# Deeper lag between the chunk logits and the chunk output matmuls in phase 2, the low-half subtraction moved to GpSimd, and the step schedule shifted to match

A Trainium2 kernel in raw Bass, reviewed for correctness before it was run.

## The reference

~~~python
import numpy as np
import jax
import jax.numpy as jnp
def _softmax(x, axis=-1):
    return jax.nn.softmax(x, axis=axis)
def _gelu(x):
    return jax.nn.gelu(x, approximate=True)
def _silu(x):
    return jax.nn.silu(x)
def _sigmoid(x):
    return jax.nn.sigmoid(x)
def _layernorm(x, axis=-1, eps=1e-05):
    m = jnp.mean(x, axis=axis, keepdims=True)
    v = jnp.var(x, axis=axis, keepdims=True)
    return (x - m) / jnp.sqrt(v + eps)
def _scatter_add(tgt, idx, src, axis=0):
    return tgt.at[idx].add(src)
def _segment_sum(src, seg, n):
    return jax.ops.segment_sum(src, seg, n)
kernel_name = 'mk_recurrent_d2_jaxref_r8_a2907b'
def setup_inputs(seed: int=0):
    np.random.seed(seed)
    _w = jnp.asarray
    def _L0_attn_setup():
        import jax, jax.numpy as jnp
        import numpy as np
        HIDDEN = 128
        B, S = (8, 256)
        key = jax.random.key(seed)
        k_in, k_w, k_b = jax.random.split(key, 3)
        inputs = jax.random.normal(k_in, (B, S, HIDDEN), dtype=jnp.float32)
        Wq = jax.random.normal(k_w, (HIDDEN, HIDDEN), dtype=jnp.float32) / np.sqrt(HIDDEN)
        bq = jax.random.normal(k_b, (HIDDEN,), dtype=jnp.float32) * 0.01
        return {'inputs': inputs, 'Wq': Wq, 'bq': bq}
    _L0_attn_in = _L0_attn_setup()
    def _L0_ffn_setup():
        import jax, jax.numpy as jnp
        import numpy as np
        T, Z, D_DIM = (8, 256, 128)
        N_EXP, P_SLOT, H = (64, 32, 128)
        LN_EPS = 1e-05
        key = jax.random.key(seed)
        k = jax.random.split(key, 5)
        s = 0.02
        return {'x': jax.random.normal(k[0], (T, Z, D_DIM), dtype=jnp.float32), 'phi_w': jax.random.normal(k[1], (N_EXP * P_SLOT, D_DIM), dtype=jnp.float32) * s, 'phi_b': jax.random.normal(k[2], (N_EXP * P_SLOT,), dtype=jnp.float32) * s, 'expert_w': jax.random.normal(k[3], (N_EXP, D_DIM, H), dtype=jnp.float32) * s, 'expert_b': jax.random.normal(k[4], (N_EXP, H), dtype=jnp.float32) * s}
    _L0_ffn_in = _L0_ffn_setup()
    def _L1_attn_setup():
        import jax, jax.numpy as jnp
        import numpy as np
        B, S, D = (4, 512, 128)
        H = D
        C = 8.0
        def _rmsnorm(x, w, eps=1e-06):
            xf = x.astype(jnp.float32)
            norm = xf * jax.lax.rsqrt(jnp.mean(xf * xf, axis=-1, keepdims=True) + eps)
            return (norm * w).astype(x.dtype)
        key = jax.random.key(seed)
        ks = jax.random.split(key, 8)
        s = 1.0 / np.sqrt(D)
        x = jax.random.normal(ks[0], (B, S, D), dtype=jnp.float32)
        W_in = jax.random.normal(ks[1], (H, D), dtype=jnp.float32) * s
        W_ig = jax.random.normal(ks[2], (H, D), dtype=jnp.float32) * s
        b_ig = jnp.zeros((H,), dtype=jnp.float32)
        W_rg = jax.random.normal(ks[3], (H, D), dtype=jnp.float32) * s
        b_rg = jnp.zeros((H,), dtype=jnp.float32)
        lam = jax.random.uniform(ks[4], (H,), dtype=jnp.float32, minval=4.0, maxval=9.0)
        W_out = jax.random.normal(ks[5], (D, H), dtype=jnp.float32) * (1.0 / np.sqrt(H))
        h0 = jnp.zeros((1, 1, H), dtype=jnp.float32)
        norm_w = jnp.ones((H,), dtype=jnp.float32)
        return {'x': x, 'W_in': W_in, 'W_ig': W_ig, 'b_ig': b_ig, 'W_rg': W_rg, 'b_rg': b_rg, 'lam': lam, 'W_out': W_out, 'h0': h0, 'norm_w': norm_w}
    _L1_attn_in = _L1_attn_setup()
    def _L1_ffn_setup():
        import jax, jax.numpy as jnp
        import numpy as np
        DIM = 128
        def _reference_tuple_inner(x, W_r, W_k, W_v, mu_r, mu_k):
            B, T, C = x.shape
            x_prev = jnp.concatenate([jnp.zeros((B, 1, C), x.dtype), x[:, :-1, :]], axis=1)
            xr = mu_r * x + (1.0 - mu_r) * x_prev
            xk = mu_k * x + (1.0 - mu_k) * x_prev
            r = jax.nn.sigmoid(jnp.einsum('btc,dc->btd', xr, W_r))
            k = jnp.einsum('btc,dc->btd', xk, W_k)
            k_act = jnp.square(jax.nn.relu(k))
            out = r * jnp.einsum('btc,dc->btd', k_act, W_v)
            new_state = x[:, -1, :]
            return (out, new_state)
        key = jax.random.key(seed)
        ks = jax.random.split(key, 6)
        B, T, C = (8, 256, DIM)
        x = jax.random.normal(ks[0], (B, T, C), dtype=jnp.float32)
        s = 1.0 / np.sqrt(C)
        W_r = jax.random.uniform(ks[1], (C, C), jnp.float32, -s, s)
        W_k = jax.random.uniform(ks[2], (C, C), jnp.float32, -s, s)
        W_v = jax.random.uniform(ks[3], (C, C), jnp.float32, -s, s)
        mu_r = jax.random.uniform(ks[4], (C,), jnp.float32)
        mu_k = jax.random.uniform(ks[5], (C,), jnp.float32)
        return {'x': x, 'W_r': W_r, 'W_k': W_k, 'W_v': W_v, 'mu_r': mu_r, 'mu_k': mu_k}
    _L1_ffn_in = _L1_ffn_setup()
    _d = {'L0_attn_inputs': _L0_attn_in['inputs'], 'L0_attn_Wq': _L0_attn_in['Wq'], 'L0_attn_bq': _L0_attn_in['bq'], 'L0_ffn_phi_w': _L0_ffn_in['phi_w'], 'L0_ffn_phi_b': _L0_ffn_in['phi_b'], 'L0_ffn_expert_w': _L0_ffn_in['expert_w'], 'L0_ffn_expert_b': _L0_ffn_in['expert_b'], 'L1_attn_W_in': _L1_attn_in['W_in'], 'L1_attn_W_ig': _L1_attn_in['W_ig'], 'L1_attn_b_ig': _L1_attn_in['b_ig'], 'L1_attn_W_rg': _L1_attn_in['W_rg'], 'L1_attn_b_rg': _L1_attn_in['b_rg'], 'L1_attn_lam': _L1_attn_in['lam'], 'L1_attn_W_out': _L1_attn_in['W_out'], 'L1_attn_h0': _L1_attn_in['h0'], 'L1_attn_norm_w': _L1_attn_in['norm_w'], 'L1_ffn_W_r': _L1_ffn_in['W_r'], 'L1_ffn_W_k': _L1_ffn_in['W_k'], 'L1_ffn_W_v': _L1_ffn_in['W_v'], 'L1_ffn_mu_r': _L1_ffn_in['mu_r'], 'L1_ffn_mu_k': _L1_ffn_in['mu_k']}
    _x0 = _d['L0_attn_inputs']
    _d['L0_attn_inputs'] = jax.random.normal(jax.random.fold_in(jax.random.key(seed), 1), (16, 512, 128), dtype=_x0.dtype)
    del _x0
    return _d
def reference(L0_attn_inputs, L0_attn_Wq, L0_attn_bq, L0_ffn_phi_w, L0_ffn_phi_b, L0_ffn_expert_w, L0_ffn_expert_b, L1_attn_W_in, L1_attn_W_ig, L1_attn_b_ig, L1_attn_W_rg, L1_attn_b_rg, L1_attn_lam, L1_attn_W_out, L1_attn_h0, L1_attn_norm_w, L1_ffn_W_r, L1_ffn_W_k, L1_ffn_W_v, L1_ffn_mu_r, L1_ffn_mu_k):
    def _L0_attn_ref(inputs, Wq, bq):
        import jax, jax.numpy as jnp
        import numpy as np
        HIDDEN = 128
        B, S = (8, 256)
        Q = jnp.einsum('bsh,hd->bsd', inputs, Wq) + bq
        K = Q
        V = Q
        scale = 1.0 / jnp.sqrt(jnp.float32(HIDDEN))
        scores = jnp.einsum('bqh,bkh->bqk', Q, K) * scale
        probs = jax.nn.softmax(scores, axis=-1)
        out = jnp.einsum('bqk,bkh->bqh', probs, V)
        return out
    def _L0_ffn_ref(x, phi_w, phi_b, expert_w, expert_b):
        import jax, jax.numpy as jnp
        import numpy as np
        T, Z, D_DIM = (8, 256, 128)
        N_EXP, P_SLOT, H = (64, 32, 128)
        LN_EPS = 1e-05
        t, z, d = x.shape
        n = expert_w.shape[0]
        p = phi_w.shape[0] // n
        logits = (jnp.einsum('tzd,ed->tze', x, phi_w) + phi_b).reshape(t, z, n, p)
        D = jax.nn.softmax(logits, axis=3)
        C = jax.nn.softmax(logits, axis=2)
        X_tilde = jnp.einsum('tznp,tzd->npd', D, x)
        X_tilde = jnp.clip(X_tilde, -33000.0, 65000.0)
        mu = jnp.mean(X_tilde, axis=-1, keepdims=True)
        var = jnp.mean(jnp.square(X_tilde - mu), axis=-1, keepdims=True)
        X_tilde = (X_tilde - mu) * jax.lax.rsqrt(var + LN_EPS)
        X_tilde = jnp.tanh(X_tilde)
        Y_tilde = jnp.einsum('npd,ndH->npH', X_tilde, expert_w) + expert_b[:, None, :]
        Y = jnp.einsum('tznp,npH->tzH', C, Y_tilde)
        return Y
    def _L1_attn_ref(x, W_in, W_ig, b_ig, W_rg, b_rg, lam, W_out, h0, norm_w):
        import jax, jax.numpy as jnp
        import numpy as np
        B, S, D = (4, 512, 128)
        H = D
        C = 8.0
        def _rmsnorm(x, w, eps=1e-06):
            xf = x.astype(jnp.float32)
            norm = xf * jax.lax.rsqrt(jnp.mean(xf * xf, axis=-1, keepdims=True) + eps)
            return (norm * w).astype(x.dtype)
        x_proj = jnp.einsum('bsd,hd->bsh', x, W_in)
        i_t = jax.nn.sigmoid(jnp.einsum('bsd,hd->bsh', x, W_ig) + b_ig)
        r_t = jax.nn.sigmoid(jnp.einsum('bsd,hd->bsh', x, W_rg) + b_rg)
        log_a = jnp.log(jax.nn.sigmoid(lam) + 1e-08)
        a_t = jnp.exp(C * r_t * log_a)
        gated = jnp.sqrt(1.0 - a_t * a_t + 1e-06) * (i_t * x_proj)
        h_init = jnp.broadcast_to(h0[0, 0], (x.shape[0], h0.shape[-1]))
        def step(h, inp):
            a, g = inp
            h = a * h + g
            return (h, h)
        xs = (jnp.swapaxes(a_t, 0, 1), jnp.swapaxes(gated, 0, 1))
        _, hs = jax.lax.scan(step, h_init, xs)
        out = jnp.swapaxes(hs, 0, 1)
        out = _rmsnorm(out, norm_w)
        return jnp.einsum('bsh,dh->bsd', out, W_out)
    def _L1_ffn_ref(x, W_r, W_k, W_v, mu_r, mu_k):
        import jax, jax.numpy as jnp
        import numpy as np
        DIM = 128
        def _reference_tuple_inner(x, W_r, W_k, W_v, mu_r, mu_k):
            B, T, C = x.shape
            x_prev = jnp.concatenate([jnp.zeros((B, 1, C), x.dtype), x[:, :-1, :]], axis=1)
            xr = mu_r * x + (1.0 - mu_r) * x_prev
            xk = mu_k * x + (1.0 - mu_k) * x_prev
            r = jax.nn.sigmoid(jnp.einsum('btc,dc->btd', xr, W_r))
            k = jnp.einsum('btc,dc->btd', xk, W_k)
            k_act = jnp.square(jax.nn.relu(k))
            out = r * jnp.einsum('btc,dc->btd', k_act, W_v)
            new_state = x[:, -1, :]
            return (out, new_state)
        return _reference_tuple_inner(x, W_r, W_k, W_v, mu_r, mu_k)[0]
    x = L0_attn_inputs
    xn = _layernorm(x, axis=-1)
    s = _L0_attn_ref(xn, L0_attn_Wq, L0_attn_bq)
    g = _silu(_L0_ffn_ref(xn, L0_ffn_phi_w, L0_ffn_phi_b, L0_ffn_expert_w, L0_ffn_expert_b))
    x = x + s * g
    xn = _layernorm(x, axis=-1)
    s = _L1_attn_ref(xn, L1_attn_W_in, L1_attn_W_ig, L1_attn_b_ig, L1_attn_W_rg, L1_attn_b_rg, L1_attn_lam, L1_attn_W_out, L1_attn_h0, L1_attn_norm_w)
    g = _silu(_L1_ffn_ref(xn, L1_ffn_W_r, L1_ffn_W_k, L1_ffn_W_v, L1_ffn_mu_r, L1_ffn_mu_k))
    x = x + s * g
    return x
_drawn_inputs = setup_inputs
def setup_inputs(seed=0):
    import zlib
    import numpy as np
    out = dict(_drawn_inputs(seed))
    spreads = {'L1_attn_b_ig': (0.0, 2.0),
     'L1_attn_b_rg': (0.0, 2.0),
     'L1_attn_h0': (0.0, 0.8),
     'L1_attn_norm_w': (1.0, 0.6)}
    factors = {'L0_attn_bq': 56.11,
     'L0_ffn_phi_w': 2.95,
     'L0_ffn_phi_b': 64.0,
     'L1_attn_W_rg': 35.968,
     'L1_attn_lam': 24.264,
     'L1_ffn_W_r': 5.904,
     'L1_ffn_mu_r': 8.0,
     'L1_attn_W_in': 35.739,
     'L1_attn_W_ig': 41.523}
    for name, (base, spread) in spreads.items():
        noise = np.random.default_rng([zlib.crc32(name.encode()), seed]).standard_normal(out[name].shape)
        drawn = base * np.exp(spread * noise) if base else spread * noise
        out[name] = jnp.asarray(drawn.astype(out[name].dtype))
    for name, factor in factors.items():
        out[name] = (out[name] * factor).astype(out[name].dtype)
    return out
~~~

## The kernel before

This version passed the check below.

Parts that the change does not touch are left out, as marked.

~~~python
from contextlib import ExitStack
import concourse.bass as bass
import concourse.mybir as mybir
import numpy as np
F32 = mybir.dt.float32
F32R = mybir.dt.float32r
BF16 = mybir.dt.bfloat16
ALU = mybir.AluOpType
ACT = mybir.ActivationFunctionType
AX_X = mybir.AxisListType.X
P = 128
TILE = 128
BANK = 512
PE, ACTE, DVE, POOL, SP = "tensor", "scalar", "vector", "gpsimd", "sync"
V_BQ, V_BIG, V_BRG, V_LAM, V_H0, V_NORM, V_MUR, V_MUK = range(8)
W_Q, W_IN, W_IG, W_RG, W_OUT, W_R, W_K, W_V = range(8)
class Stage:
    def __init__(self, sem, producer, inc=1, credit=0):
        self.sem, self.producer, self.inc, self.credit = sem, producer, inc, credit
    def after(self, unit):
        return (unit + 1) * self.inc + self.credit
class Steps:
# ... lines 23 to 35 left out
def build(nc, t):
    TOK = t["x"].shape[0]
    NT = TOK // TILE
    SLOTS = t["phiT"].shape[1]
    NEXP = t["expert_b"].shape[0]
    NP = SLOTS // NEXP
    HALVES = 2
    HS = SLOTS // HALVES
    HN = NEXP // HALVES
    SEQ = 512
    NB = TOK // SEQ
    TPB = SEQ // TILE
    CH = SLOTS // P
    EPC = P // NP
    G = 2 * NP
    assert HN == NP == 32 and HS == 2 * BANK and SEQ == BANK
    root = ExitStack()
    def sb(stack, name, shape, dt=F32):
        return stack.enter_context(nc.sbuf_tensor(name, shape, dt))
    def psum(stack, name, shape, dt=F32):
        return stack.enter_context(nc.psum_tensor(name, shape, dt))
    def stage(name, producer, inc=1, credit=0):
        return Stage(root.enter_context(nc.semaphore(name)), producer, inc, credit)
# ... lines 59 to 68 left out
    with root:
        XT = sb(root, "xn_transposed", [P, NT, 2, TILE], F32R)
        PHI = sb(root, "phi_transposed", [P, 2, SLOTS], F32R)
        LSE = sb(root, "lse_over_experts", [3 * NP, TOK], BF16)
        YHI = sb(root, "expert_out_high", [P, CH, P], F32R)
        YLO = sb(root, "expert_out_low", [P, CH, P], F32R)
        WRAW = sb(root, "weights", [P, 8, P])
        WHI = sb(root, "weights_high", [P, 4, P], F32R)
        WLO = sb(root, "weights_low", [P, 4, P], F32R)
        VEC = sb(root, "vectors", [P, 8])
        VX = sb(root, "derived_vectors", [P, 8])
        IDENT = sb(root, "identity", [P, P])
        IDENTB = sb(root, "identity_bf16", [P, P], BF16)
        MEAN = sb(root, "ones_over_width", [P, P])
        MINUS_P = sb(root, "minus_slot_pick", [3 * NP, P], BF16)
        EPS = sb(root, "epsilons", [P, 5])
        def hi_f32(ap):
            return ap.bitcast(F32)
        XND = nc.dram_tensor("xn_rows", (TOK, P), F32).ap()
        xnd = XND.rearrange("(n p) d -> p n d", p=P)
        both = ExitStack()
        SM = sb(both, "slot_max", [P, HALVES, NT, NP])
        SS = sb(both, "slot_sum", [P, HALVES, NT, NP])
        XTT = sb(both, "x_tilde", [P, SLOTS])
# ... lines 93 to 95 left out
        with ExitStack() as ph:
            XN = [SM[:, :, :, :].rearrange("q h t p -> q (h t p)").rearrange("q (n d) -> q n d", d=P),
# ... lines 98 to 131 left out
            QX = NT // 4
            def phase0(op, eng):
# ... lines 134 to 183 left out
                def inverse(q):
# ... lines 185 to 187 left out
                    rstd_ready[q] = n[0] - 1
                def normalise(g):
                    ready = [(s_dve, rstd_ready[g // 4])]
                    for j in range(2):
# ... lines 192 to 217 left out
                def shift_phi():
                    for k in range(4):
# ... lines 220 to 224 left out
                        op(POOL, lambda e, cols=cols: e.tensor_tensor(
                            PHI[:, 1, cols], phi_raw[:, cols], hi_f32(PHI[:, 0, cols]), ALU.subtract),
                           [(s_ph, k), (s_id, made[0] - 1)], s_pl)
                    op(DVE, lambda e: e.tensor_tensor(WRAW[:, W_Q, :], WRAW[:, W_Q, :], wc[:, :], ALU.subtract),
                       [(s_pc, 4)], s_ps)
                    op(ACTE, lambda e: e.activation(WHI[:, :, :], WRAW[:, 0:4, :], ACT.Copy), [(s_ps, 4)], s_ph)
                    op(POOL, lambda e: e.tensor_tensor(WLO[:, :, :], WRAW[:, 0:4, :], hi_f32(WHI[:, :, :]),
                                                       ALU.subtract), [(s_ph, 4)], s_pl)
                statistics(0)
                statistics(1)
                inverse(0)
                for g in range(NB + 1):
# ... lines 237 to 242 left out
                    if g < NB:
                        normalise(g)
                    if g > 0:
                        split(g - 1)
# ... lines 247 to 267 left out
        with ExitStack() as ph:
# ... lines 269 to 294 left out
            s_rz = stage("p1_expert_sum_inverse", DVE)
            s_cs = stage("p1_slot_half_sum", POOL)
            s_sm = stage("p1_slot_shift_kept", ACTE)
            s_dd = [stage(f"p1_dispatch{k}", POOL) for k in range(2)]
            s_ss = stage("p1_slot_sum", DVE)
            s_xa = [stage(f"p1_x_tilde{k}", PE) for k in range(2)]
# ... lines 301 to 307 left out
            def slot(op, h, u, v, first, last, u_ok=True, v_ok=True, w_ok=True, s_ok=True,
# ... lines 309 to 312 left out
                if xs_ok:
                    op(SP, lambda e: e.dma_start(hi_f32(xs[c][:, :, :]), hi_f32(
                        XT[:, bass.ds(u + 1, 1), :, :].rearrange("q o a k -> q (o a) k"))),
                       [(s_l[1], a - 1)], s_xs[c])
# ... lines 317 to 339 left out
                if v_ok:
                    op(PE, lambda e: e.matmul(tr[c][:, :], hi_f32(mr[c][:, :]), IDENT[:, :], start=True, stop=True),
                       [(s_mm, a - 1), (s_mt, a - 3)], s_tr)
                if u_ok:
# ... lines 344 to 365 left out
                if u_ok:
                    op(ACTE, lambda e: e.activation(mr[b][:, :], mx[b][:, :], ACT.Copy),
                       [(s_mx2, a), (s_mx, 2 * a + 1), (s_tr, a - 2), (s_sm, a - 2)], s_mm)
                    op(ACTE, lambda e: e.activation(
                        SM[:, h, bass.ds(u, 1), :].rearrange("q o p -> q (o p)"), hi_f32(mr[b][:, HN:G]), ACT.Copy),
                       [(s_mm, a)], s_sm)
                def bank_max(k):
# ... lines 373 to 393 left out
                if v_ok:
                    for k in range(2):
                        cols = slice(k * BANK, (k + 1) * BANK)
                        op(POOL, lambda e, k=k, cols=cols: e.tensor_tensor(
                            dd[c][:, cols].rearrange("q (n p) -> q n p", p=NP),
                            ed[c][:, cols].rearrange("q (n p) -> q n p", p=NP),
                            rz[c][:, k * HN // 2:(k + 1) * HN // 2].unsqueeze(2).broadcast_to([P, HN // 2, NP]),
                            ALU.mult), [(s_rz, a - 1), (s_xa[k], a - 3)], s_dd[k])
                    op(POOL, lambda e: e.tensor_tensor(cs[c][:, :], ec[c][:, 0:BANK], ec[c][:, BANK:HS], ALU.add),
                       [(s_ec[0], a - 1), (s_ec[1], a - 1), (s_ss, a - 3)], s_cs)
                    op(POOL, lambda e: e.tensor_tensor(cs[c][:, 0:BANK // 2], cs[c][:, 0:BANK // 2],
                                                       cs[c][:, BANK // 2:BANK], ALU.add),
                       [(s_cs, 2 * (a - 1))], s_cs)
            s_mx2 = stage("p1_slot_max", DVE)
            UNROLL = 4
            def phase1(op, eng):
                for h in range(HALVES):
                    op(SP, lambda e: e.dma_start(hi_f32(xs[0][:, :, :]), hi_f32(XT[:, 0, :, :])),
                       [(s_l[1], h * NT - 2)], s_xs[0])
                    for u in range(4):
# ... lines 414 to 426 left out
        with ExitStack() as ph:
# ... lines 428 to 433 left out
            EG = 8
# ... lines 435 to 449 left out
            def phase1b(op, eng):
# ... lines 451 to 474 left out
                ys = {}
                clip, mean, cen, squ, var, ln, rs, hat, th = ({} for _ in range(9))
                for q, cols in enumerate(quarter):
                    clip[q] = vec(lambda e, cols=cols: e.tensor_scalar(XTT[:, cols], XTT[:, cols], -33000.0, 65000.0,
                                                                       ALU.max, ALU.min))
                for q, cols in enumerate(quarter):
                    mean[q] = pe(lambda e, cols=cols, q=q: e.matmul(pm[q][:, :], MEAN[:, :], XTT[:, cols],
                                                                    start=True, stop=True), [clip[q]])
                for q, cols in enumerate(quarter):
                    cen[q] = vec(lambda e, cols=cols, q=q: e.tensor_tensor(xc[:, cols], XTT[:, cols], pm[q][:, :],
                                                                           ALU.subtract), [mean[q]])
                    squ[q] = act(lambda e, cols=cols: e.activation(sq[:, cols], xc[:, cols], ACT.Square), [cen[q]])
                for q, cols in enumerate(quarter):
# ... lines 488 to 516 left out
                for c in range(CH):
                    for j in range(EPC):
                        n = c * EPC + j
                        op(PE, lambda e, c=c, j=j, n=n: e.matmul(
                            py[c % 2][j * NP:(j + 1) * NP, 0:P], XTT[:, n * NP:(n + 1) * NP], ew[n // EG % 2][:, n % EG, :],
                            start=True, stop=True),
                           [(s_ewg[n // EG % 2], n // EG // 2), th[c * P // BANK]] + ([ys[c - 2]] if c >= 2 else [])
                           if j == 0 else (), s_p if j == EPC - 1 else None)
                    npe[0] += 1
                    yp = (s_p, npe[0] - 1)
                    ys[c] = vec(lambda e, c=c: e.tensor_tensor(yf[:, c, :], py[c % 2][:, 0:P], eb[:, c, :], ALU.add),
                                [yp, (s_ew, EPC - 1)])
                    if (c + 1) % (EG // EPC) == 0 and (c + 1) // (EG // EPC) + 1 < NEXP // EG:
                        load_experts((c + 1) // (EG // EPC) + 1)
                quads = [slice(c, c + 4) for c in range(0, CH, 4)]
                for n, cc in enumerate(quads):
                    yh = act(lambda e, cc=cc: e.activation(YHI[:, cc, :], yf[:, cc, :], ACT.Copy), [ys[cc.stop - 1]])
                    vec(lambda e, cc=cc: e.tensor_tensor(YLO[:, cc, :], yf[:, cc, :], hi_f32(YHI[:, cc, :]),
                                                         ALU.subtract), [yh])
                for g in range(NT // 8):
                    for k in range(8):
                        op(PE, lambda e, g=g, k=k: e.transpose(
                            pt[g % 2][:, k, :], l3[:, 8 * g + k, :, :].rearrange("q a p -> q (a p)"), IDENTB[:, :]),
                           [l_lo, (s_lc, g - 2)] if k == 0 else (), s_lt if k == 7 else None)
                    op(ACTE, lambda e, g=g: e.activation(
                        LSE[:, g * 8 * TILE:(g + 1) * 8 * TILE].rearrange("r (k n) -> r k n", n=TILE),
                        pt[g % 2][:, :, :], ACT.Copy), [(s_lt, g)], s_lc)
            phase(phase1b)
        both.close()
        with ExitStack() as ph:
            LAG = 2
            RC = LAG
            cf = [sb(ph, f"cf{k}", [P, SEQ]) for k in range(2)]
            chi = [sb(ph, f"chi{k}", [P, SEQ], F32R) for k in range(RC)]
            clo = [sb(ph, f"clo{k}", [P, SEQ], F32R) for k in range(RC)]
            yt = sb(ph, "yt", [P, SEQ])
            names = ("qf", "e0", "e1", "e2", "e3", "st", "xraw", "ty", "x1", "xc", "sq", "rs", "x1k",
                     "ti", "tg", "aa", "a2", "hh", "xr", "xk", "kr", "f1")
            B = {n: sb(ph, "b_" + n, [P, SEQ]) for n in names}
            XP = sb(ph, "xn1", [P, SEQ + 1])
            R = {n: sb(ph, "r_" + n, [P, SEQ], F32R) for n in ("qh", "ql", "vh", "vl", "xh", "xl")}
            pth = [sb(ph, f"pth{k}", [P, SEQ], F32R) for k in range(2)]
            ptl = [sb(ph, f"ptl{k}", [P, SEQ], F32R) for k in range(2)]
            nmx = sb(ph, "nmx", [P, 4 * TPB])
            lgp = [psum(ph, f"lgp{k}", [P, SEQ]) for k in range(2)]
            yac = psum(ph, "yac", [P, SEQ])
            at = [psum(ph, f"at{k}", [P, SEQ]) for k in range(2)]
            lp = [psum(ph, f"lp{k}", [P, SEQ]) for k in range(3)]
            c_l = stage("c_logits", PE)
            c_e = stage("c_exp", ACTE)
            c_h = stage("c_high", DVE)
            c_s = stage("c_low", DVE)
            c_y = stage("c_y", PE)
            side = []
            def once(name, producer, inc=1, credit=1):
                s = stage(name, producer, inc, credit)
                side.append(s)
                return s
            y_c = once("y_copied", ACTE)
            ALL = dict(
                q_p=PE, q_f=ACTE, q_h=DVE, q_l=DVE, v_p=PE, v_h=ACTE, v_l=DVE,
                o_c=ACTE,
                xr_dma=SP, out_dma=SP,
                t_y=ACTE, u_y=DVE, us=POOL, res=DVE, x1k=ACTE, mn=PE, xc=DVE, sq=ACTE, vr=PE, ln=ACTE, rs=ACTE, xn=DVE,
                xh=DVE, xl=DVE, p_r=PE, p_i=PE, p_x=PE, t_r=ACTE, t_i=ACTE, a=ACTE, ix=DVE, a2=ACTE, om=DVE,
                sl=ACTE, sr=ACTE, gt=DVE, hh=DVE, hq=ACTE, hm=PE, hl=ACTE, hr=ACTE, po=PE, o1=DVE,
                wr=POOL, wk=POOL, xr=DVE, xk=DVE, pr=PE, pk=PE, tr2=ACTE, kr=ACTE, ka=ACTE, pv=PE, f1=DVE,
                tf=ACTE, f2=DVE, f3=DVE, f4=DVE)
            FOUR = dict(s=PE, m=DVE, n=DVE, x=ACTE, z=DVE, p=DVE, w=PE, k=PE, kh=ACTE, kl=DVE)
            S4 = {n: stage("a_" + n, who) for n, who in FOUR.items()}
            S = {n: once("b_" + n, who, credit=16 if who == SP else 1, inc=16 if who == SP else 1)
                 for n, who in ALL.items()}
            def tiles_of(i, part):
                return XT[:, bass.ds(i * TPB, TPB), part, :]
            def chunk_logits(op, i, c):
                g = i * CH + c
                cols = slice(c * P, (c + 1) * P)
                out = lgp[c % 2][:, :]
                op(PE, lambda e: e.matmul(out, MINUS_P[:, :], LSE[:, bass.ds(i * SEQ, SEQ)], start=True, stop=False),
                   [(c_e, g - 2)])
                op(PE, lambda e: e.matmul(out, PHI[:, 0, cols], tiles_of(i, 0), start=False, stop=False))
                op(PE, lambda e: e.matmul(out, PHI[:, 0, cols], tiles_of(i, 1), start=False, stop=False))
                op(PE, lambda e: e.matmul(out, PHI[:, 1, cols], tiles_of(i, 0), start=False, stop=True), done=c_l)
                op(ACTE, lambda e: e.activation(cf[c % 2][:, :], out, ACT.Exp),
                   [(c_l, g), (c_s, g - 2)], c_e)
                op(DVE, lambda e: e.tensor_copy(chi[c % RC][:, :], cf[c % 2][:, :]),
                   [(c_e, g), (c_y, g - RC)], c_h)
                op(DVE, lambda e: e.tensor_tensor(clo[c % RC][:, :], cf[c % 2][:, :], hi_f32(chi[c % RC][:, :]),
                                                  ALU.subtract), [(c_h, g)], c_s)
            def chunk_y(op, i, c):
                g = i * CH + c
                op(PE, lambda e: e.matmul(yac[:, :], YHI[:, c, :], chi[c % RC][:, :], start=c == 0, stop=False),
                   [(c_h, g)] + ([(y_c, i - 1)] if c == 0 else []))
                op(PE, lambda e: e.matmul(yac[:, :], YLO[:, c, :], chi[c % RC][:, :], start=False, stop=False))
                op(PE, lambda e: e.matmul(yac[:, :], YHI[:, c, :], clo[c % RC][:, :], start=False, stop=c == CH - 1),
                   [(c_s, g)], c_y)
            def three(op, out, w, hi, lo, waits, done):
                op(PE, lambda e: e.matmul(out, WHI[:, w, :], hi(), start=True, stop=False), waits)
                op(PE, lambda e: e.matmul(out, WHI[:, w, :], lo(), start=False, stop=False))
                op(PE, lambda e: e.matmul(out, WLO[:, w, :], hi(), start=False, stop=True), done=done)
            def attention(op, i):
                j = lambda n, back=0: (S[n], i - back)
                q = lambda n, k, back=0: (S4[n], (i - back) * TPB + k)
                scale = float(P) ** -0.5
                steps = {}
                def project():
                    three(op, at[0][:, :], W_Q, lambda: tiles_of(i, 0), lambda: tiles_of(i, 1), [j("o_c", 1)], S["q_p"])
                    op(ACTE, lambda e: e.activation(B["qf"][:, :], at[0][:, :], ACT.Identity,
                                                    bias=VEC[:, V_BQ:V_BQ + 1]), [j("q_p"), j("v_p", 1)], S["q_f"])
                def project_split():
                    op(DVE, lambda e: e.tensor_copy(R["qh"][:, :], B["qf"][:, :]), [j("q_f"), q("s", TPB-1, 1)], S["q_h"])
                    op(DVE, lambda e: e.tensor_tensor(R["ql"][:, :], B["qf"][:, :], hi_f32(R["qh"][:, :]),
                                                      ALU.subtract), [j("q_h")], S["q_l"])
                def values():
                    for k in range(TPB):
                        cols = slice(k * TILE, (k + 1) * TILE)
                        op(PE, lambda e, cols=cols: e.transpose(at[1][:, cols], B["qf"][:, cols], IDENT[:, :]),
                           [j("q_f"), q("kl", TPB-1, 1)] if k == 0 else (), S["v_p"] if k == TPB - 1 else None)
                def values_split():
                    op(ACTE, lambda e: e.activation(R["vh"][:, :], at[1][:, :], ACT.Copy), [j("v_p"), q("w", TPB-1, 1)], S["v_h"])
                    op(DVE, lambda e: e.tensor_tensor(R["vl"][:, :], at[1][:, :], hi_f32(R["vh"][:, :]), ALU.subtract),
                       [j("v_h")], S["v_l"])
                steps.update(project=project, project_split=project_split, values=values, values_split=values_split)
                def block(r):
# ... lines 641 to 644 left out
                    E = B[f"e{r}"][:, :]
# ... lines 646 to 669 left out
                    def turn_split():
                        op(ACTE, lambda e: e.activation(pth[k % 2][:, :], at[1][:, :], ACT.Copy),
                           [q("k", k), q("w", k-2) if k >= 2 else q("w", k+2, 1)], S4["kh"])
                        op(DVE, lambda e: e.tensor_tensor(ptl[k % 2][:, :], at[1][:, :], hi_f32(pth[k % 2][:, :]),
                                                          ALU.subtract), [q("kh", k)], S4["kl"])
                    def weigh():
# ... lines 676 to 683 left out
                for r in range(TPB):
                    block(r)
                def attended():
                    op(ACTE, lambda e: e.activation(B["st"][:, :], at[0][:, :], ACT.Copy),
                       [q("w", TPB-1), (S["us"], i - 1)], S["o_c"])
                steps.update(attended=attended)
                return steps
            def layer1(op, i):
# ... lines 692 to 697 left out
                def af(out, in_, func, waits, done, **kw):
                    op(ACTE, lambda e: e.activation(out[:, :], in_[:, :], func, **kw), waits, S[done])
                def y_copy():
                    op(ACTE, lambda e: e.activation(yt[:, :], yac[:, :], ACT.Copy),
                       [(c_y, i * CH + CH - 1), j("u_y", 1)], y_c)
                    af(B["ty"], yt, ACT.Tanh, [(y_c, i), j("res", 1)], "t_y", scale=0.5)
                def silu_y():
                    op(DVE, lambda e: e.scalar_tensor_tensor(B["ty"][:, :], B["ty"][:, :], 1.0, yt[:, :],
                                                             ALU.add, ALU.mult), [j("t_y")], S["u_y"])
                    tt(POOL, B["ty"], B["ty"], B["st"], ALU.mult, [j("u_y"), (S["o_c"], i)], "us")
                def residual():
                    op(SP, lambda e: e.dma_start(B["xraw"][:, :], t["xT"][:, bass.ds(i * SEQ, SEQ)]),
                       [j("res", 1)], S["xr_dma"])
                    op(DVE, lambda e: e.scalar_tensor_tensor(B["x1"][:, :], B["ty"][:, :], 0.5, B["xraw"][:, :],
                                                             ALU.mult, ALU.add),
                       [j("us"), j("xr_dma"), j("x1k", 1)], S["res"])
                def keep():
                    af(B["x1k"], B["x1"], ACT.Copy, [j("res"), j("f4", 1)], "x1k")
                def mean():
                    op(PE, lambda e: e.matmul(lp[0][:, :], MEAN[:, :], B["x1"][:, :], start=True, stop=True),
                       [j("res"), j("f1", 1)], S["mn"])
                    tt(DVE, B["xc"], B["x1"], lp[0], ALU.subtract, [j("mn"), j("xn", 1)], "xc")
                def squares():
                    af(B["sq"], B["xc"], ACT.Square, [j("xc"), j("vr", 1)], "sq")
                def variance():
                    op(PE, lambda e: e.matmul(lp[1][:, :], MEAN[:, :], B["sq"][:, :], start=True, stop=True),
                       [j("sq"), j("ix", 1), j("hl", 1)], S["vr"])
                def deviation():
                    af(B["rs"], lp[1], ACT.Ln, [j("vr"), j("xn", 1)], "ln", bias=one(EPS, 0))
                    af(B["rs"], B["rs"], ACT.Exp, [j("ln")], "rs", scale=-0.5)
                def normalise():
                    op(DVE, lambda e: e.tensor_tensor(x_in, B["xc"][:, :], B["rs"][:, :], ALU.mult),
                       [j("rs"), j("wk", 1)], S["xn"])
                def normalised_split():
                    op(DVE, lambda e: e.tensor_copy(R["xh"][:, :], x_in), [j("xn"), j("p_x", 1)], S["xh"])
                    op(DVE, lambda e: e.tensor_tensor(R["xl"][:, :], x_in, hi_f32(R["xh"][:, :]), ALU.subtract),
                       [j("xh")], S["xl"])
                hi, lo = (lambda: R["xh"][:, :]), (lambda: R["xl"][:, :])
                def decay_gate():
                    three(op, lp[2][:, :], W_RG, hi, lo, [j("xl"), j("o1", 1)], S["p_r"])
                def decay_tanh():
                    af(B["tg"], lp[2], ACT.Tanh, [j("p_r"), j("a", 1)], "t_r", scale=0.5, bias=one(VX, 1))
                def decay():
                    af(B["aa"], B["tg"], ACT.Exp, [j("t_r"), j("f4", 1)], "a", scale=one(VX, 2), bias=one(VX, 2))
                    af(B["a2"], B["aa"], ACT.Square, [j("a"), j("hm", 1)], "a2")
                def input_gate():
                    three(op, lp[0][:, :], W_IG, hi, lo, [j("xc")], S["p_i"])
                def input_tanh():
                    af(B["ti"], lp[0], ACT.Tanh, [j("p_i"), j("out_dma", 1)], "t_i", scale=0.5, bias=one(VX, 0))
                def input_product():
                    three(op, lp[1][:, :], W_IN, hi, lo, [j("ln")], S["p_x"])
                def gated():
                    op(DVE, lambda e: e.scalar_tensor_tensor(B["ti"][:, :], B["ti"][:, :], 1.0, lp[1][:, :],
                                                             ALU.add, ALU.mult), [j("t_i"), j("p_x")], S["ix"])
                    op(DVE, lambda e: e.tensor_scalar(B["a2"][:, :], B["a2"][:, :], -1.0, 1.0, ALU.mult, ALU.add),
                       [j("a2")], S["om"])
                def mix_previous():
                    for n, dst in ((0, "wr"), (1, "wk")):
                        op(POOL, lambda e, n=n: e.tensor_tensor(
                            B["xr" if n == 0 else "xk"][:, :], x_prev, one(VX, 3 + n).broadcast_to([P, SEQ]),
                            ALU.mult),
                           [j("xn"), j("tf" if n == 0 else "pk", 1), j("f2", 1)], S[dst])
                def mix():
                    for n, k, src, dst in ((0, V_MUR, "xr", "xr"), (1, V_MUK, "xk", "xk")):
                        op(DVE, lambda e, k=k, src=src, dst=dst: e.scalar_tensor_tensor(
                            B[dst][:, :], x_in, one(VEC, k), B[src][:, :], ALU.mult, ALU.add),
                           [j("wr" if n == 0 else "wk")], S[dst])
                def ffn_r():
                    op(PE, lambda e: e.matmul(lp[0][:, :], WRAW[:, W_R, :], B["xr"][:, :], start=True, stop=True),
                       [j("xr"), j("t_i")], S["pr"])
                def ffn_r_tanh():
                    af(B["f1"], lp[0], ACT.Tanh, [j("pr"), j("f4", 1)], "tr2", scale=0.5)
                def ffn_k():
                    op(PE, lambda e: e.matmul(lp[2][:, :], WRAW[:, W_K, :], B["xk"][:, :], start=True, stop=True),
                       [j("xk"), j("t_r")], S["pk"])
                def ffn_k_squared():
                    af(B["kr"], lp[2], ACT.Relu, [j("pk"), j("f2", 1)], "kr")
                    af(B["kr"], B["kr"], ACT.Square, [j("kr")], "ka")
# ... lines 776 to 783 left out
                def ffn_silu():
                    op(DVE, lambda e: e.scalar_tensor_tensor(B["f1"][:, :], B["xr"][:, :], 1.0, B["kr"][:, :],
                                                             ALU.add, ALU.mult), [j("tf")], S["f2"])
                def input_scale():
                    af(B["a2"], B["a2"], ACT.Ln, [j("om")], "sl", bias=one(EPS, 1))
                    af(B["a2"], B["a2"], ACT.Exp, [j("sl")], "sr", scale=0.5)
                def scan():
                    op(DVE, lambda e: e.scalar_tensor_tensor(B["ti"][:, :], B["ti"][:, :], 0.5, B["a2"][:, :],
                                                             ALU.mult, ALU.mult), [j("sr"), j("ix")], S["gt"])
                    op(DVE, lambda e: e.tensor_tensor_scan(B["hh"][:, :], B["aa"][:, :], B["ti"][:, :],
                                                           one(VEC, V_H0), ALU.mult, ALU.add),
                       [j("gt"), j("a"), j("po", 1)], S["hh"])
                def state_squares():
                    af(B["a2"], B["hh"], ACT.Square, [j("hh")], "hq")
                def state_out():
                    op(PE, lambda e: e.matmul(lp[2][:, :], WRAW[:, W_OUT, :], B["hh"][:, :], start=True, stop=True),
                       [j("hh"), j("kr")], S["po"])
                def state_mean():
                    op(PE, lambda e: e.matmul(lp[1][:, :], MEAN[:, :], B["a2"][:, :], start=True, stop=True),
                       [j("hq"), j("ix")], S["hm"])
                def state_norm():
                    af(B["aa"], lp[1], ACT.Ln, [j("hm")], "hl", bias=one(EPS, 1))
                    af(B["aa"], B["aa"], ACT.Exp, [j("hl")], "hr", scale=-0.5)
                def output():
                    op(DVE, lambda e: e.tensor_tensor(B["aa"][:, :], lp[2][:, :], B["aa"][:, :], ALU.mult),
                       [j("po"), j("hr")], S["o1"])
# ... lines 810 to 812 left out
                       [j("f3"), j("x1k")], S["f4"])
                    op(SP, lambda e: e.dma_start(t["out"][:, bass.ds(i * SEQ, SEQ)], B["ti"][:, :]),
                       [j("f4")], S["out_dma"])
                def table_tanh():
                    op(ACTE, lambda e: e.preload_act_table_set("exp_and_others"))
                def table_ln():
                    op(ACTE, lambda e: e.preload_act_table_set("natural_log_exp_and_others"))
                return {f.__name__: f for f in (
                    y_copy, silu_y, residual, keep, mean, squares, variance, deviation, normalise, normalised_split,
                    decay_gate, decay_tanh, decay, input_gate, input_tanh, input_product, gated, mix_previous, mix,
                    ffn_r, ffn_r_tanh, ffn_k, ffn_k_squared, ffn_v, ffn, ffn_tanh, ffn_silu, input_scale, scan,
                    state_squares, state_out, state_mean, state_norm, output, table_tanh, table_ln)}
            BEFORE, AFTER = False, True
            SCHEDULE = [
                (0, 0, AFTER, "project"),
                (0, 1, BEFORE, "project_split"),
                (0, 1, AFTER, "values"),
                (0, 2, BEFORE, "values_split"),
                (0, 2, AFTER, "scores0"),
                (0, 3, AFTER, "exponential0"),
                (0, 4, BEFORE, "weights0"),
                (0, 3, AFTER, "scores1"),
                (0, 4, AFTER, "exponential1"),
                (0, 5, BEFORE, "weights1"),
                (0, 4, AFTER, "scores2"),
                (0, 5, AFTER, "exponential2"),
                (0, 6, BEFORE, "weights2"),
                (0, 5, AFTER, "scores3"),
                (0, 6, AFTER, "exponential3"),
                (0, 7, BEFORE, "weights3"),
                (0, 7, AFTER, "turn0"),
                (0, 8, BEFORE, "turn_split0"),
                (0, 8, AFTER, "weigh0"),
                (0, 9, AFTER, "turn1"),
                (0, 10, BEFORE, "turn_split1"),
                (0, 10, AFTER, "weigh1"),
                (0, 11, AFTER, "turn2"),
                (0, 12, BEFORE, "turn_split2"),
                (0, 12, AFTER, "weigh2"),
                (0, 13, AFTER, "turn3"),
                (0, 14, BEFORE, "turn_split3"),
                (0, 14, AFTER, "weigh3"),
                (0, 15, BEFORE, "attended"),
                (1, 1, AFTER, "y_copy"),
                (1, 1, AFTER, "table_ln"),
                (1, 2, BEFORE, "silu_y"),
                (1, 3, AFTER, "residual"),
                (1, 5, AFTER, "mean"),
                (1, 6, BEFORE, "squares"),
                (1, 6, AFTER, "variance"),
                (1, 7, BEFORE, "deviation"),
                (1, 7, AFTER, "normalise"),
                (1, 7, AFTER, "table_tanh"),
                (1, 8, BEFORE, "normalised_split"),
                (1, 8, BEFORE, "mix_previous"),
                (1, 8, AFTER, "decay_gate"),
                (1, 9, BEFORE, "decay_tanh"),
                (1, 9, BEFORE, "mix"),
                (1, 9, BEFORE, "keep"),
                (1, 9, AFTER, "decay"),
                (1, 9, AFTER, "input_gate"),
                (1, 10, BEFORE, "input_tanh"),
                (1, 10, AFTER, "input_product"),
                (1, 11, BEFORE, "gated"),
                (1, 11, AFTER, "ffn_r"),
                (1, 12, BEFORE, "ffn_r_tanh"),
                (1, 12, AFTER, "ffn_k"),
                (1, 13, BEFORE, "ffn_k_squared"),
                (1, 14, AFTER, "ffn_v"),
                (1, 15, BEFORE, "ffn"),
                (1, 15, AFTER, "ffn_tanh"),
                (2, 0, BEFORE, "ffn_silu"),
                (2, 2, BEFORE, "input_scale"),
                (2, 2, AFTER, "scan"),
                (2, 3, AFTER, "state_squares"),
                (2, 3, AFTER, "state_out"),
                (2, 4, AFTER, "state_mean"),
                (2, 5, BEFORE, "state_norm"),
                (2, 5, BEFORE, "output"),
            ]
            def iteration(op, i, lags=(0, 1, 2)):
                steps = {lag: {**attention(op, i - lag), **layer1(op, i - lag)} for lag in lags}
                def place(c, where):
                    for lag, chunk, side_, name in SCHEDULE:
                        if lag in lags and chunk == c and side_ == where:
                            steps[lag][name]()
                for c in range(CH):
                    place(c, BEFORE)
                    if 0 in lags:
                        chunk_logits(op, i, c)
                    if c >= LAG and 0 in lags:
                        chunk_y(op, i, c - LAG)
                    elif c < LAG and 1 in lags:
                        chunk_y(op, i - 1, CH - LAG + c)
                    place(c, AFTER)
            def phase2(op, eng):
                op(DVE, lambda e: e.memset(XP[:, 0:1], 0.0), done=s_zero)
                op(POOL, lambda e: e.nop(), [(s_zero, 0)])
                iteration(op, 0, (0,))
                iteration(op, 1, (0, 1))
                with eng.Fori(2, NB) as i:
                    iteration(op, i)
                iteration(op, NB, (1, 2))
                iteration(op, NB + 1, (2,))
                op(SP, lambda e: e.nop(), [(S["out_dma"], NB - 1)])
            s_zero = stage("zero_column", DVE)
            phase(phase2, side)
def kernel(**inputs):
    import concourse.bacc as bacc
# ... lines 922 to 942 left out
    for name, value in arrays.items():
        value = np.ascontiguousarray(value)
        feed[f"in_{name}"] = value
        t[name] = nc.dram_tensor(f"in_{name}", value.shape, mybir.dt.from_np(value.dtype), kind="ExternalInput").ap()
    t["out"] = nc.dram_tensor("out_t", (d, tokens), F32, kind="ExternalOutput").ap()
# ... lines 948 to 952 left out
~~~

## The change

Phase 2 runs the expert combine as sixteen chunks per sequence block: logits, exp, a high/low split, and three accumulating matmuls into `yac`. The change lets the output matmuls trail the logits by three chunks instead of two, with three `chi`/`clo` buffers, so that PE waits less for the split. The low-half subtraction moves from the busy Vector engine to GpSimd. The attention and layer-1 steps slide by about one chunk so that `y_copy` still follows the last output matmul of the block before.

~~~diff
--- before.py
+++ after.py
@@ -543,9 +543,9 @@
                         pt[g % 2][:, :, :], ACT.Copy), [(s_lt, g)], s_lc)
             phase(phase1b)
         both.close()
         with ExitStack() as ph:
-            LAG = 2
+            LAG = 3
             RC = LAG
             cf = [sb(ph, f"cf{k}", [P, SEQ]) for k in range(2)]
             chi = [sb(ph, f"chi{k}", [P, SEQ], F32R) for k in range(RC)]
             clo = [sb(ph, f"clo{k}", [P, SEQ], F32R) for k in range(RC)]
@@ -564,9 +564,9 @@
             lp = [psum(ph, f"lp{k}", [P, SEQ]) for k in range(3)]
             c_l = stage("c_logits", PE)
             c_e = stage("c_exp", ACTE)
             c_h = stage("c_high", DVE)
-            c_s = stage("c_low", DVE)
+            c_s = stage("c_low", POOL)
             c_y = stage("c_y", PE)
             side = []
             def once(name, producer, inc=1, credit=1):
                 s = stage(name, producer, inc, credit)
@@ -600,9 +600,9 @@
                 op(ACTE, lambda e: e.activation(cf[c % 2][:, :], out, ACT.Exp),
                    [(c_l, g), (c_s, g - 2)], c_e)
                 op(DVE, lambda e: e.tensor_copy(chi[c % RC][:, :], cf[c % 2][:, :]),
                    [(c_e, g), (c_y, g - RC)], c_h)
-                op(DVE, lambda e: e.tensor_tensor(clo[c % RC][:, :], cf[c % 2][:, :], hi_f32(chi[c % RC][:, :]),
+                op(POOL, lambda e: e.tensor_tensor(clo[c % RC][:, :], cf[c % 2][:, :], hi_f32(chi[c % RC][:, :]),
                                                   ALU.subtract), [(c_h, g)], c_s)
             def chunk_y(op, i, c):
                 g = i * CH + c
                 op(PE, lambda e: e.matmul(yac[:, :], YHI[:, c, :], chi[c % RC][:, :], start=c == 0, stop=False),
@@ -839,57 +839,57 @@
                 (0, 6, BEFORE, "weights2"),
                 (0, 5, AFTER, "scores3"),
                 (0, 6, AFTER, "exponential3"),
                 (0, 7, BEFORE, "weights3"),
-                (0, 7, AFTER, "turn0"),
-                (0, 8, BEFORE, "turn_split0"),
-                (0, 8, AFTER, "weigh0"),
-                (0, 9, AFTER, "turn1"),
-                (0, 10, BEFORE, "turn_split1"),
-                (0, 10, AFTER, "weigh1"),
-                (0, 11, AFTER, "turn2"),
-                (0, 12, BEFORE, "turn_split2"),
-                (0, 12, AFTER, "weigh2"),
-                (0, 13, AFTER, "turn3"),
-                (0, 14, BEFORE, "turn_split3"),
-                (0, 14, AFTER, "weigh3"),
-                (0, 15, BEFORE, "attended"),
-                (1, 1, AFTER, "y_copy"),
-                (1, 1, AFTER, "table_ln"),
-                (1, 2, BEFORE, "silu_y"),
-                (1, 3, AFTER, "residual"),
-                (1, 5, AFTER, "mean"),
-                (1, 6, BEFORE, "squares"),
-                (1, 6, AFTER, "variance"),
-                (1, 7, BEFORE, "deviation"),
-                (1, 7, AFTER, "normalise"),
-                (1, 7, AFTER, "table_tanh"),
-                (1, 8, BEFORE, "normalised_split"),
-                (1, 8, BEFORE, "mix_previous"),
-                (1, 8, AFTER, "decay_gate"),
-                (1, 9, BEFORE, "decay_tanh"),
-                (1, 9, BEFORE, "mix"),
-                (1, 9, BEFORE, "keep"),
-                (1, 9, AFTER, "decay"),
-                (1, 9, AFTER, "input_gate"),
-                (1, 10, BEFORE, "input_tanh"),
-                (1, 10, AFTER, "input_product"),
-                (1, 11, BEFORE, "gated"),
-                (1, 11, AFTER, "ffn_r"),
-                (1, 12, BEFORE, "ffn_r_tanh"),
-                (1, 12, AFTER, "ffn_k"),
-                (1, 13, BEFORE, "ffn_k_squared"),
+                (0, 8, AFTER, "turn0"),
+                (0, 9, BEFORE, "turn_split0"),
+                (0, 9, AFTER, "weigh0"),
+                (0, 10, AFTER, "turn1"),
+                (0, 11, BEFORE, "turn_split1"),
+                (0, 11, AFTER, "weigh1"),
+                (0, 12, AFTER, "turn2"),
+                (0, 13, BEFORE, "turn_split2"),
+                (0, 13, AFTER, "weigh2"),
+                (0, 14, AFTER, "turn3"),
+                (0, 15, BEFORE, "turn_split3"),
+                (0, 15, AFTER, "weigh3"),
+                (1, 0, BEFORE, "attended"),
+                (1, 2, AFTER, "y_copy"),
+                (1, 2, AFTER, "table_ln"),
+                (1, 3, BEFORE, "silu_y"),
+                (1, 4, AFTER, "residual"),
+                (1, 6, AFTER, "mean"),
+                (1, 7, BEFORE, "squares"),
+                (1, 7, AFTER, "variance"),
+                (1, 8, BEFORE, "deviation"),
+                (1, 8, AFTER, "normalise"),
+                (1, 8, AFTER, "table_tanh"),
+                (1, 9, BEFORE, "normalised_split"),
+                (1, 9, BEFORE, "mix_previous"),
+                (1, 9, AFTER, "decay_gate"),
+                (1, 10, BEFORE, "decay_tanh"),
+                (1, 10, BEFORE, "mix"),
+                (1, 10, BEFORE, "keep"),
+                (1, 10, AFTER, "decay"),
+                (1, 10, AFTER, "input_gate"),
+                (1, 11, BEFORE, "input_tanh"),
+                (1, 11, AFTER, "input_product"),
+                (1, 12, BEFORE, "gated"),
+                (1, 12, AFTER, "ffn_r"),
+                (1, 13, BEFORE, "ffn_r_tanh"),
+                (1, 13, AFTER, "ffn_k"),
+                (1, 14, BEFORE, "ffn_k_squared"),
                 (1, 14, AFTER, "ffn_v"),
                 (1, 15, BEFORE, "ffn"),
                 (1, 15, AFTER, "ffn_tanh"),
                 (2, 0, BEFORE, "ffn_silu"),
-                (2, 2, BEFORE, "input_scale"),
-                (2, 2, AFTER, "scan"),
-                (2, 3, AFTER, "state_squares"),
-                (2, 3, AFTER, "state_out"),
-                (2, 4, AFTER, "state_mean"),
-                (2, 5, BEFORE, "state_norm"),
-                (2, 5, BEFORE, "output"),
+                (2, 3, BEFORE, "input_scale"),
+                (2, 3, AFTER, "scan"),
+                (2, 4, AFTER, "state_squares"),
+                (2, 5, AFTER, "state_out"),
+                (2, 5, AFTER, "state_mean"),
+                (2, 6, BEFORE, "state_norm"),
+                (2, 6, BEFORE, "output"),
             ]
             def iteration(op, i, lags=(0, 1, 2)):
                 steps = {lag: {**attention(op, i - lag), **layer1(op, i - lag)} for lag in lags}
                 def place(c, where):
~~~

## The check

The check is the build for the chip, then a run in the instruction-level simulator with its race detector on. The run must end, and the outputs must be finite and agree with the reference within bounds. The ways it can end:

A. it passes
B. a data race: two accesses to the same memory (SBUF, PSUM or DRAM) that nothing orders, a PSUM bank conflict among them
C. a semaphore race: a wait that different increments can meet, or an increment or clear that is not ordered with a wait and can change what the wait sees
D. deadlock or hang: instructions wait on each other for ever, whether the build finds the cycle, the simulator stops, or the run times out
E. NaN or inf turns up in an output or on the way
F. wrong values: finite, but they differ from the reference by more than the check allows
G. a read of memory that was never written or still holds another tile's data, or an access out of bounds
H. the build refuses the kernel: no space, an operand or instruction that the hardware rules do not allow, or a check of the builder such as low-precision accumulation
I. the chip stops the program with an error

## The review, before the run

**Ring of `chi`/`clo` (least trusted).** `RC = LAG` is now 3 and the slot is `chi[c % RC]`. Here `c` restarts at 0 in every block, while the guard `(c_y, g - RC)` counts the running unit `g = i * CH + c`. `SLOTS` is 64·32 = 2048, so `CH` = 16. With RC = 2, 16 % 2 = 0 and slot and guard agreed. With RC = 3, 16 % 3 = 1 and they part at each block boundary.

Slots at the end of block i-1 are chunk 13 → 1, 14 → 2, 15 → 0. Chunk 0 of block i then takes slot 0, last used by chunk 15, which is unit g-1. Its guard only asks for unit g-3 (chunk 13). Chunks 1 and 2 take slots last used four units back, so they are covered.

Readers of slot 0 that may still be pending at unit 16:
- PE: `chunk_y(op, i - 1, CH - LAG + c)` reads chunk 15 at c = 2 of the next block, after logits 16, 17 and 18.
- GpSimd: the subtraction for unit 15 reads `chi[0]`.

DVE's copy for unit 16 waits for `(c_e, 16)` and `(c_y, 13)`. Exp 16 waits for `(c_l, 16)` and `(c_s, 14)`. None of these implies GpSimd's unit 15 or PE's `c_y` 15.

The reverse order is missing too. Before `chunk_y` 15, PE waits for `c_e` up to unit 16, `c_h`/`c_s` up to 15, `q_f`, `o_c` and the previous block's `kl`. None follows `c_h` 16. `scores0` comes later, at (2, AFTER). So DVE's write and both reads are unordered.

GpSimd's write of `clo[0]` for unit 16 has the same conflict with PE's read of `clo[0]` for chunk 15. It waits only for `c_h` 16.

The overwrite is also likely in time. Logits 18 and the DVE copy both start from exp 16, and four 512-column matmuls precede `chunk_y` 15. Chunk 15 would then be weighted with the next block's probabilities. The race detector should report the conflict before any comparison of outputs. It first arises at the start of iteration 1.

**Other buffers and semaphores, found safe.**
- `cf[c % 2]`: 16 is even. Exp waits for `(c_s, g - 2)`, which follows the GpSimd subtraction and, through `c_h`, the DVE copy.
- `lgp[c % 2]`: the logits wait for `(c_e, g - 2)`.
- `yac`: `chunk_y(i, 0)` is at c = 3 and waits for `(y_c, i - 1)`. `y_copy` is at (1, 2, AFTER), just after chunk 15's matmuls.
- `at[0]`/`st`: `attended` at (1, 0, BEFORE) precedes `project` at (0, 0, AFTER), which waits for `o_c`. The write of `st` waits for `us`.
- `at[1]`: the next `values` waits for the last `kl`.
- `lp[0..2]`: `variance` at 7 follows `state_norm` at 6. `decay_gate` at 9 follows `output` at 6.
- Activation tables: the Ln steps lie between `table_ln` at 2 and `table_tanh` at 8.
- `c_s` still has one producer and one increment per chunk, so its counts hold.

**Deadlock.** Apart from the DVE copy's `(c_y, g - RC)`, whose matmuls come just after the logits in the same chunk and wait for nothing of unit g, each engine's waits point to earlier places in the schedule. GpSimd's added work sits before `us` and `wr`/`wk` without closing a cycle.

**Space.** Root tensors take about 124.5 kB per partition. Phase 2 takes about 86.1 kB, including 4 KiB more for the ring. The sum is about 210.6 kB. The Trainium skill's SBUF page gives roughly 208 KiB (212,992 B) usable, so it fits narrowly.

**Operand rules.** GpSimd reads and writes only SBUF here. Writing an F32R output from GpSimd already occurs for `PHI` and `WLO`.

**Numerics.** The subtraction is the same operation on another engine.

Chances: A 3%, B 89%, C 1%, D 1%, E 0.5%, F 3%, G 0.5%, H 2%, I 0%.

Forecast: B.

## The result

The version failed with a data race.

~~~text
RaceCondition: Single-core race (core 0)
WRITE(chi0) without proper synchronization with prior op READ(chi0) which is Pool instruction #551, but this WRITE is only synchronized with Pool instructions through #550.
Prior Instruction I-5928 :  PL TensorTensor wait:S[c_high]>=16 out=[dt.float32r@clo0_set:[[512, 128], [1, 512]]] in=[dt.float32@cf1_set:[[512, 128], [1, 512]], dt.float32@chi0_set:[[512, 128], [1, 512]]] op=AluOpType.subtract  update:S[c_low]++1
Current Instruction I-5478 : DVE TensorCopy wait:S[c_y]>=14 out=[dt.float32r@chi0_set:[[512, 128], [1, 512]]] in=[dt.float32@cf0_set:[[512, 128], [1, 512]]]  update:S[c_high]++1
~~~

## The repair

A later version passed the same check. Against the failing version:

~~~diff
--- before.py
+++ after.py
@@ -539,24 +539,24 @@
                             pt[g % 2][:, k, :], l3[:, 8 * g + k, :, :].rearrange("q a p -> q (a p)"), IDENTB[:, :]),
                            [l_lo, (s_lc, g - 2)] if k == 0 else (), s_lt if k == 7 else None)
                     op(ACTE, lambda e, g=g: e.activation(
                         LSE[:, g * 8 * TILE:(g + 1) * 8 * TILE].rearrange("r (k n) -> r k n", n=TILE),
                         pt[g % 2][:, :, :], ACT.Copy), [(s_lt, g)], s_lc)
             phase(phase1b)
         both.close()
         with ExitStack() as ph:
             LAG = 3
-            RC = LAG
+            RC = 4
             cf = [sb(ph, f"cf{k}", [P, SEQ]) for k in range(2)]
             chi = [sb(ph, f"chi{k}", [P, SEQ], F32R) for k in range(RC)]
             clo = [sb(ph, f"clo{k}", [P, SEQ], F32R) for k in range(RC)]
             yt = sb(ph, "yt", [P, SEQ])
-            names = ("qf", "e0", "e1", "e2", "e3", "st", "xraw", "ty", "x1", "xc", "sq", "rs", "x1k",
+            names = ("qf", "e0", "e1", "e2", "e3", "st", "xraw", "ty", "x1", "xc", "x1k",
                      "ti", "tg", "aa", "a2", "hh", "xr", "xk", "kr", "f1")
             B = {n: sb(ph, "b_" + n, [P, SEQ]) for n in names}
             XP = sb(ph, "xn1", [P, SEQ + 1])
             R = {n: sb(ph, "r_" + n, [P, SEQ], F32R) for n in ("qh", "ql", "vh", "vl", "xh", "xl")}
             pth = [sb(ph, f"pth{k}", [P, SEQ], F32R) for k in range(2)]
             ptl = [sb(ph, f"ptl{k}", [P, SEQ], F32R) for k in range(2)]
             nmx = sb(ph, "nmx", [P, 4 * TPB])
             lgp = [psum(ph, f"lgp{k}", [P, SEQ]) for k in range(2)]
             yac = psum(ph, "yac", [P, SEQ])
@@ -694,45 +694,45 @@
                 x_in = XP[:, 1:SEQ + 1]
                 x_prev = XP[:, 0:SEQ]
                 def tt(who, out, a, b, f, waits, done):
                     op(who, lambda e: e.tensor_tensor(out[:, :], a[:, :], b[:, :], f), waits, S[done])
                 def af(out, in_, func, waits, done, **kw):
                     op(ACTE, lambda e: e.activation(out[:, :], in_[:, :], func, **kw), waits, S[done])
                 def y_copy():
                     op(ACTE, lambda e: e.activation(yt[:, :], yac[:, :], ACT.Copy),
                        [(c_y, i * CH + CH - 1), j("u_y", 1)], y_c)
-                    af(B["ty"], yt, ACT.Tanh, [(y_c, i), j("res", 1)], "t_y", scale=0.5)
+                    af(B["ty"], yt, ACT.Tanh, [(y_c, i), j("xn", 1)], "t_y", scale=0.5)
                 def silu_y():
                     op(DVE, lambda e: e.scalar_tensor_tensor(B["ty"][:, :], B["ty"][:, :], 1.0, yt[:, :],
                                                              ALU.add, ALU.mult), [j("t_y")], S["u_y"])
                     tt(POOL, B["ty"], B["ty"], B["st"], ALU.mult, [j("u_y"), (S["o_c"], i)], "us")
                 def residual():
                     op(SP, lambda e: e.dma_start(B["xraw"][:, :], t["xT"][:, bass.ds(i * SEQ, SEQ)]),
                        [j("res", 1)], S["xr_dma"])
                     op(DVE, lambda e: e.scalar_tensor_tensor(B["x1"][:, :], B["ty"][:, :], 0.5, B["xraw"][:, :],
                                                              ALU.mult, ALU.add),
                        [j("us"), j("xr_dma"), j("x1k", 1)], S["res"])
                 def keep():
                     af(B["x1k"], B["x1"], ACT.Copy, [j("res"), j("f4", 1)], "x1k")
                 def mean():
                     op(PE, lambda e: e.matmul(lp[0][:, :], MEAN[:, :], B["x1"][:, :], start=True, stop=True),
                        [j("res"), j("f1", 1)], S["mn"])
                     tt(DVE, B["xc"], B["x1"], lp[0], ALU.subtract, [j("mn"), j("xn", 1)], "xc")
                 def squares():
-                    af(B["sq"], B["xc"], ACT.Square, [j("xc"), j("vr", 1)], "sq")
+                    af(B["ty"], B["xc"], ACT.Square, [j("xc")], "sq")
                 def variance():
-                    op(PE, lambda e: e.matmul(lp[1][:, :], MEAN[:, :], B["sq"][:, :], start=True, stop=True),
+                    op(PE, lambda e: e.matmul(lp[1][:, :], MEAN[:, :], B["ty"][:, :], start=True, stop=True),
                        [j("sq"), j("ix", 1), j("hl", 1)], S["vr"])
                 def deviation():
-                    af(B["rs"], lp[1], ACT.Ln, [j("vr"), j("xn", 1)], "ln", bias=one(EPS, 0))
-                    af(B["rs"], B["rs"], ACT.Exp, [j("ln")], "rs", scale=-0.5)
+                    af(B["ty"], lp[1], ACT.Ln, [j("vr")], "ln", bias=one(EPS, 0))
+                    af(B["ty"], B["ty"], ACT.Exp, [j("ln")], "rs", scale=-0.5)
                 def normalise():
-                    op(DVE, lambda e: e.tensor_tensor(x_in, B["xc"][:, :], B["rs"][:, :], ALU.mult),
+                    op(DVE, lambda e: e.tensor_tensor(x_in, B["xc"][:, :], B["ty"][:, :], ALU.mult),
                        [j("rs"), j("wk", 1)], S["xn"])
                 def normalised_split():
                     op(DVE, lambda e: e.tensor_copy(R["xh"][:, :], x_in), [j("xn"), j("p_x", 1)], S["xh"])
                     op(DVE, lambda e: e.tensor_tensor(R["xl"][:, :], x_in, hi_f32(R["xh"][:, :]), ALU.subtract),
                        [j("xh")], S["xl"])
                 hi, lo = (lambda: R["xh"][:, :]), (lambda: R["xl"][:, :])
                 def decay_gate():
                     three(op, lp[2][:, :], W_RG, hi, lo, [j("xl"), j("o1", 1)], S["p_r"])
                 def decay_tanh():
~~~

## Which parts matter

Each of these was run through the same check:

- only the part of the repair at lines 548 to 548 (from `RC = LAG`) of the failing version: was refused by the build ("AssertionError: ran out of SBUF while allocating tensor ptl1 (dt.float32r[128, 512]); need 2048B, have 224B (base=229120, top=229344) /   line 948, in kernel: build(nc, t) /   line 559, in build: ptl = [sb(ph, f"ptl{k}", [P, SEQ], F32R) for k in range(2)]")
- only the part of the repair at lines 703 to 703 (from `af(B["ty"], yt, ACT.Tanh, [(y_c, i), j("res", 1)], "t_y", scale=0.5)`) of the failing version: failed with a data race, as before
- only the part of the repair at lines 721 to 729 (from `af(B["sq"], B["xc"], ACT.Square, [j("xc"), j("vr", 1)], "sq")`) of the failing version: failed with a data race, as before
- the repair without its part at lines 548 to 548 (from `RC = LAG`) of the failing version: failed with a data race, as before
- the repair without its part at lines 553 to 553 (from `names = ("qf", "e0", "e1", "e2", "e3", "st", "xraw", "ty", "x1", "xc",`) of the failing version: was refused by the build ("AssertionError: ran out of SBUF while allocating tensor ptl1 (dt.float32r[128, 512]); need 2048B, have 224B (base=229120, top=229344) /   line 948, in kernel: build(nc, t) /   line 559, in build: ptl = [sb(ph, f"ptl{k}", [P, SEQ], F32R) for k in range(2)]")
- the repair without its part at lines 703 to 703 (from `af(B["ty"], yt, ACT.Tanh, [(y_c, i), j("res", 1)], "t_y", scale=0.5)`) of the failing version: passed the check

## Why

**Cause.** The slot is picked as `chi[c % RC]` and `clo[c % RC]`, with `c` starting again at 0 in every block. The guard `(c_y, g - RC)` counts the running unit `g = i * CH + c`. Across a block boundary the two name the same earlier use only if `CH` is a multiple of `RC`.

`CH` is 16. With the old `RC` of 2 the remainder is 0. `LAG = 3` with `RC = LAG` makes it 16 % 3 = 1. Chunk 15 uses slot 0, and chunk 0 of the next block uses slot 0 again, one unit later. Its guard asks only for unit g - 3, which is chunk 13 in slot 1.

**The message.** `after(unit)` is unit + 1 for these stages.
- The write waits for `S[c_y]>=14`, so g - 3 = 13 and g = 16. That is chunk 0 of block 1, which reads `cf0` (16 % 2 = 0) and writes `chi0`.
- The prior read waits for `S[c_high]>=16`, which is unit 15. It reads `cf1` and `chi0` and writes `clo0`. It is GpSimd's subtraction for chunk 15 of block 0.
- The DVE copy also waits for `(c_e, 16)`, and exp 16 waits for `(c_s, 14)`. That orders it behind GpSimd's unit 14 only, which fits "through #550" against #551.

**A second reader.** PE reads `chi[0]` for chunk 15 at c = 2 of the next block. By the code no wait puts that before the copy for unit 16. `clo[0]` has the same gap against GpSimd's write for unit 16. The tool printed one pair, so neither of these was seen reported.

**The cure.** `RC = 4` removes the fault: 16 % 4 = 0, so the slot's last user is always unit g - 4, which is what the guard waits for. One wait covers both readers. The last matmul of `chunk_y` waits for `(c_s, g)`, so `c_y` for a unit implies that GpSimd has finished reading its slot. This is real ordering. The repair without this line failed with the race as before.

**Space.** One more `chi` and one more `clo` cost 2 × 512 × 4 B = 4,096 B per partition. `RC = 4` alone was refused at `ptl1`, needing 2048 B with 224 B left. Dropping `sq` and `rs` from `names` gives back 4,096 B. The repair without that line was refused with the same message. The edits at lines 721 to 729 move those two uses into `B["ty"]`, and the shortened list needs them because `B` is built from it. The repair without only those lines is not run. On their own they leave the race.

**Not needed.** Line 703 (`j("xn", 1)` for `j("res", 1)`) can go: the repair without it passed. `y_copy` waits for `c_y` of its own block's chunk 15. On PE those matmuls come after the previous block's `decay_gate`, which waits for `xl` and so follows `xn`.

`LAG = 3`, the GpSimd subtraction and the shifted schedule all stay in the passing version. None of them is wrong by itself.

**Not settled.** With the subtraction left on DVE, the PE pair should still be unordered by the code; this is not run. A value error was never observed, because the detector stopped first.

## On a chip

Yes, it can do harm: the code lets DVE overwrite `chi0` while GpSimd or PE has yet to read chunk 15's values, which would give a wrong `clo` or a wrong sum in `yac` with no error. The Trainium skill's architecture overview says the engines run in parallel, synchronise only through semaphores, and that unsynchronised access to the same memory is a real hazard. How often the timing would go wrong on a chip is not run.

## The review in hindsight

The review was right in letter and cause. The deciding step was setting the slot index against the guard's index: "With RC = 3, 16 % 3 = 1 and they part at each block boundary." It then worked out unit 16 against unit 15 and listed GpSimd's subtraction as a pending reader. The tool printed exactly that pair, with the `c_y` wait for unit 13 that the review had derived, and with GpSimd ordered only through #550, which fits the review's `(c_s, 14)`.

Its timing argument used the PE reader only, while the reported conflict is the GpSimd one, whose read stands earlier in the schedule. That did not affect the forecast.

On space, the verdict that the version "fits narrowly" held, since the build went through. The refused build gives the margin: 229120 - 4096 was the base at `ptl1` with `RC` of 3. After `ptl1` and the 64 B of `nmx`, about 2.2 kB stays free below 229344. So the plain cure of a fourth buffer pair could not fit without freeing something, a consequence the review did not draw.

## What to carry to other kernels

When a ring's depth changes, check that the slot index and the unit in its guard still mean the same earlier use. A slot taken from a counter that restarts each block, guarded by the unit one ring depth back in a running count, matches its guard at a block boundary only if the ring's depth divides the block's length, so work out the first slot of a new block by hand. List every engine that reads the slot and make sure the guard follows all of them, and check the per-partition space before deepening the ring.
